# A change to a kernel

A Trainium2 kernel in raw Bass. Each change is traced through the code before it is run; then its result is given, and at the end why.

## The kernel

This version passes the check below. Parts that the changes do not touch are left out, as marked.

~~~python
import concourse.bass as bass
from concourse import mybir
from contextlib import ExitStack
NODES, EDGES = 3125, 103125
NS, NV, NREL, HID = 16, 4, 8, 32
FD = 3 * NS
EPS = 1e-5
P = 128
TILE_G = 4
GROUP = TILE_G * P
STEPS = -(-EDGES // (2 * GROUP))
GROUPS = 2 * STEPS
TILES = GROUPS * TILE_G
LO4, LO8, LO16 = 784, 392, 196
NPAD = 4 * LO4
CH = 98
C4, C8, C16 = LO4 // CH, LO8 // CH, LO16 // CH
NQ = NPAD // CH
Y1_EACH = 2 * C8
F1 = NS + 3 * NV + 1
M1 = 4 * F1
FT = NS + 3 * NV + NREL
RT = NV + FT
NW1 = (NS + NV) * NS
HALF = GROUP // 2
H1AT = 64
HROWS = FD + 1
PADS = NPAD - NODES
RING = 4
SEG_ACT = 2
LOW_ACT = 3
# ... lines 32 to 37 left out
def gnn_kernel(nc, x, dst, src, typ, attr, vec, w1, fcb, w2a, w2b, bn0, bn1, rw1, rr1, rb1, rw2, rr2, rb2,
               cst16, cst32, out):
    f32, bf16, f16, i32, f32r = mybir.dt.float32, mybir.dt.bfloat16, mybir.dt.float16, mybir.dt.int32, mybir.dt.float32r
    ALU, ACT, AX = mybir.AluOpType, mybir.ActivationFunctionType, mybir.AxisListType.X
    ds = bass.ds
    hid_d = nc.dram_tensor("hid_d", (GROUPS, 2, H1AT, HALF), f32, kind="Internal").ap()
    row_d = nc.dram_tensor("row_d", (NPAD, FT), f32, kind="Internal").ap()
    y1_d = nc.dram_tensor("y1_d", (NPAD * NREL, HID), f32, kind="Internal").ap()
    y2_d = nc.dram_tensor("y2_d", (NPAD * NREL, NS), f32, kind="Internal").ap()
    ctx = ExitStack()
    with ctx:
        def sb(name, shape, dt=f32):
            return ctx.enter_context(nc.sbuf_tensor(name, shape, dt))
        def sem(name):
            return ctx.enter_context(nc.semaphore(name))
        def sems(name):
            return [sem(f"{name}{b}") for b in range(2)]
# ... lines 55 to 59 left out
        rw1_s = sb("rw1_s", [P, 8, NREL * HID])
        rr1_s = sb("rr1_s", [P, 2, 4, HID])
        rw2_s = sb("rw2_s", [P, 4, NREL * NS])
        rr2_s = sb("rr2_s", [P, 2, 8, NS])
        ysb = sb("ysb", [P, C8 * 8 * NREL * HID])
        src_i, dst_i, typ_i = (ysb[:, m * TILES:(m + 1) * TILES].bitcast(i32) for m in range(3))
        cidx_i = sb("cidx_i", [P, TILES], i32)
        typ_f = sb("typ_f", [P, TILES])
        s_hi4, s_lo4, s_hi8, s_lo8 = (sb(n, [P, TILES]) for n in ("s_hi4", "s_lo4", "s_hi8", "s_lo8"))
        d_hi4, d_lo4, d_hi8, d_lo8 = (sb(n, [P, TILES]) for n in ("d_hi4", "d_lo4", "d_hi8", "d_lo8"))
        d_lo16, d_seg, bit = sb("d_lo16", [P, TILES]), sb("d_seg", [P, TILES]), sb("bit", [P, TILES])
        early = sb("early", [P, TILES * NREL // 2])
        vec_s = early[:, 0:3 * TILES].rearrange("p (t c) -> p t c", c=3)
        tsel = early[:, :].bitcast(bf16).rearrange("p (t r) -> p t r", r=NREL)
        sh = sb("sh", [P, TILES, 3])
        norm = sb("norm", [P, TILES])
# ... lines 76 to 106 left out
        x1t = sb("x1t", [P, LO8])
        ht = sb("ht", [P, LO4])
        lnm, lnv, lnr = sb("lnm", [CH, NQ]), sb("lnv", [CH, NQ]), sb("lnr", [CH, NQ])
        lnd = sb("lnd", [CH, NQ, NS])
        PS = ctx.enter_context(nc.psum_tensor("PS", [P, 8, 512], f32))
        ACC, HP, WP = 0, 2, 4
        COUNTS = PS[:, ACC:ACC + 2, LO8:LO8 + LO16 // 2]
        s_small, s_edge, s_x = sem("small_loaded"), sem("edge_arrays_loaded"), sem("x_rows_loaded")
# ... lines 115 to 117 left out
        s_hid, s_relu, s_hst = sem("hidden_made"), sem("hidden_rectified"), sems("hidden_stored")
        s_w = [sem(f"weights_made{n}") for n in range(2)]
        s_prod = [sem(f"products_made{n}") for n in range(2)]
        s_red = [sem(f"messages_made{n}") for n in range(4)]
        s_cast0 = [sem(f"first_part_cut{n}") for n in range(4)]
        s_cast1 = [sem(f"second_part_cut{n}") for n in range(4)]
        s_sub = [sem(f"rest_left{n}") for n in range(4)]
        s_mask = [sem(f"hi_onehot{n}") for n in range(4)]
        s_stk = [sem(f"stack_ready{n}") for n in range(4)]
        s_scat = [sem(f"group_summed{n}") for n in range(4)]
        s_u, s_t = sem("vector_products"), sem("relation_weight")
        s_pre, s_sqrt, s_rt = sem("edge_arrays_made"), sem("norm_squared"), sem("norm_rooted")
        s_edge_made, s_node, s_pe, s_act = sem("per_edge_ready"), sem("node_step"), sem("node_product"), sem("node_root")
        s_tab, s_ysb, s_out = sem("table_stored"), sem("table_rows_made"), sem("out_stored")
        s_late, s_yact, s_rest = sem("late_loaded"), sem("odd_table_rows_made"), sem("second_pass_arrays")
        s_dif, s_hold = [sem(f"distances_made{n}") for n in range(4)], sem("scalar_may_go")
        def k(col, n, rows_=P):
            return k32[0:rows_, col:col + n]
        HIGH = [(M1, K_H29, s_hi4), (P, K_H16, s_hi8), (P, K_H32, d_hi4), (P, K_H16, d_hi8)]
        LOW = [(s_lo4, LO4), (s_lo8, LO8), (d_lo4, LO4), (d_lo8, LO8)]
        MESSAGE = [F1, NS, HID, NS]
        REDUCTIONS = [3, 1, 1, 1]
        def message(n, b):
            f, before = MESSAGE[n], NV if n == 0 else 0
            return msg[b][:, 0:TILE_G * (before + f)].rearrange("p (t f) -> p t f", f=before + f)[:, :, before:]
        def parts(n, b, m):
            return part[b][:, m, 0:TILE_G * MESSAGE[n]].rearrange("p (t f) -> p t f", f=MESSAGE[n])
        def rests(n):
            return rest[:, 0:TILE_G * MESSAGE[n]].rearrange("p (t f) -> p t f", f=MESSAGE[n])
        def groups(eng, step):
            step(0, 0)
            step(1, 1)
            with eng.Fori(1, STEPS) as i:
                step(2 * i, 0)
                step(2 * i + 1, 1)
        def pipelined(eng, step):
            step(0, 0)
            step(1, 1)
            with eng.Fori(1, STEPS - 1) as i:
                step(2 * i, 0)
                step(2 * i + 1, 1)
            step(GROUPS - 2, 0)
            step(GROUPS - 1, 1)
        def ring_groups(eng, step):
            for g in range(2):
                step(g, g % 2, g % RING, g // RING + 1)
            with eng.Fori(0, (GROUPS - 2) // RING) as i:
                for m in range(2, 2 + RING):
                    step(RING * i + m, m % 2, m % RING, i + m // RING + 1)
        def ring_pipelined(eng, step):
            for g in range(2):
                step(g, g % 2, g % RING, g // RING + 1)
            with eng.Fori(0, (GROUPS - 2) // RING - 1) as i:
                for m in range(2, 2 + RING):
                    step(RING * i + m, m % 2, m % RING, i + m // RING + 1)
            for g in range(GROUPS - RING, GROUPS):
                step(g, g % 2, g % RING, g // RING + 1)
        def first(g, n=2):
            return isinstance(g, int) and g < n
        def last_group(g):
            return isinstance(g, int) and g == GROUPS - 1
        def turn(g, b):
            return g // 2 + 1 if isinstance(g, int) else (g - b) // 2 + 1
        block = ctx.enter_context(nc.Block())
        @block.sync
        def _(eng):
            eng.dma_start(vec_s, vec).then_inc(s_edge, 16)
            for t, s in ((typ_i, typ), (src_i, src), (dst_i, dst)):
                eng.dma_start(t[:, :], s).then_inc(s_edge, 16)
            for t, s in ((k16, cst16), (w1_s, w1), (fcb_s, fcb), (w2a_s[0:HROWS], w2a),
                         (w2a_s[H1AT:H1AT + HROWS], w2a), (w2b_s[0:HROWS], w2b),
                         (w2b_s[H1AT:H1AT + HROWS], w2b)):
                eng.dma_start(t[:, :], s).then_inc(s_small, 16)
            def load_late():
                for t, s in ((k32, cst32), (bn0_s, bn0), (bn1_s, bn1), (rb1_s, rb1), (rb2_s, rb2)):
                    eng.dma_start(t[:, :], s).then_inc(s_late, 16)
                xv = x.rearrange("(h c p) f -> c p h f", c=C8, p=CH)
                for c in range(C8):
                    eng.dma_start(xr[:, c, :].rearrange("p (h f) -> p h f", h=8), xv[c]).then_inc(s_x, 16)
                eng.wait_ge(s_zero, 1)
                for h in range(8):
                    eng.dma_start(rw1_s[h * NS:(h + 1) * NS, h, :], rw1).then_inc(s_blk, 16)
                    eng.dma_start(rr1_s[h * NS:(h + 1) * NS, h % 2, h // 2, :], rr1).then_inc(s_blk, 16)
                    eng.dma_start(rr2_s[(h // 2) * HID:(h // 2 + 1) * HID, h % 2, h, :], rr2).then_inc(s_blk, 16)
                for h in range(4):
                    eng.dma_start(rw2_s[h * HID:(h + 1) * HID, h, :], rw2).then_inc(s_blk, 16)
            def pass1(g, b):
                if not first(g):
                    eng.wait_ge(s_hid, g - 1)
                at = ds(g, 1) if not isinstance(g, int) else slice(g, g + 1)
                eng.dma_start(attr_s[b][:, :], attr[at, :, :].rearrange("a k n -> k (a n)")).then_inc(s_in[0][b], 16)
            groups(eng, pass1)
            load_late()
            for b in range(2):
                eng.wait_ge(s_hst[b], 32 * STEPS)
            def pass2(g, b):
                if not first(g):
                    eng.wait_ge(s_w[1], 2 * (g - 1))
                at = ds(g, 1) if not isinstance(g, int) else slice(g, g + 1)
                eng.dma_start(hid[b][:, :], hid_d[at, :, :, :].rearrange("a o k n -> (o k) (a n)")).then_inc(s_in[1][b], 16)
            eng.wait_ge(s_w[0], 2 * GROUPS)
            groups(eng, pass2)
            yd = y1_d.rearrange("(h c p r) f -> c p h (r f)", h=8, c=C8, p=CH)
            for c in range(C8):
                eng.wait_ge(s_ysb, 2 * (c + 1))
                eng.wait_ge(s_yact, 2 * (c + 1))
                eng.dma_start(yd[c], ysb[0:CH, c * 8 * NREL * HID:(c + 1) * 8 * NREL * HID]
                              .rearrange("p (h r) -> p h r", h=8)).then_inc(s_tab, 16)
            yd = y2_d.rearrange("(h c p r) f -> c p h (r f)", h=4, c=C4, p=CH)
            for c in range(C4):
                even, odd = Y1_EACH + c // 2 + 1, Y1_EACH + (c + 1) // 2
                eng.wait_ge(s_ysb, even)
                eng.wait_ge(s_yact, odd)
                eng.dma_start(yd[c], ysb[0:CH, c * 512:(c + 1) * 512].rearrange("p (h r) -> p h r", h=4))\
                   .then_inc(s_tab, 16)
            eng.wait_ge(s_node, NODE_OUT)
            ov = out.rearrange("(h c p) f -> c p h f", c=C8, p=CH)
            for c in range(C8):
                eng.dma_start(ov[c], x2[:, c, :].rearrange("p (h f) -> p h f", h=8)).then_inc(s_out, 16)
            eng.wait_ge(s_out, 16 * C8)
        @block.gpsimd
        def _(eng):
            for t in (rw1_s, rw2_s):
                eng.memset(t[:, :, :], 0.0)
            for t in (rr1_s, rr2_s):
                last = eng.memset(t[:, :, :, :], 0.0)
            last.then_inc(s_zero, 1)
            eng.wait_ge(s_zero, 1)
            def gather(n, g, idx, table, width, room=0):
                r = g % RING
                for u in range(TILE_G):
                    eng.indirect_dma_start(rows[r][:, u * (width + room) + room:(u + 1) * (width + room)], None, table,
                                           bass.IndirectOffsetOnAxis(idx[:, g * TILE_G + u:g * TILE_G + u + 1], 0))\
                       .then_inc(s_gat[n][r], 16)
            eng.wait_ge(s_edge, 64)
            for g in range(GROUPS):
                if g >= RING:
                    eng.wait_ge(s_prod[0], 2 * (g - RING + 1))
                gather(0, g, dst_i, x, NS)
            eng.wait_ge(s_prod[0], 2 * GROUPS)
            eng.wait_ge(s_tab, 16)
            for g in range(GROUPS):
                if g >= RING:
                    eng.wait_ge(s_prod[1], 2 * (g - RING + 1))
                gather(1, g, dst_i, row_d, FT, NV)
            eng.wait_ge(s_prod[1], 2 * GROUPS)
            eng.wait_ge(s_pre, 1)
            eng.wait_ge(s_tab, 16 * (1 + C8))
            for g in range(GROUPS):
                if g >= RING:
                    eng.wait_ge(s_red[2], g - RING + 1)
                gather(2, g, cidx_i, y1_d, HID)
            eng.wait_ge(s_red[2], GROUPS)
            eng.wait_ge(s_tab, 16 * (1 + C8 + C4))
            for g in range(GROUPS):
                if g >= RING:
                    eng.wait_ge(s_red[3], g - RING + 1)
                gather(3, g, cidx_i, y2_d, NS)
        @block.tensor
        def _(eng):
            mm = nc.tensor.matmul
            eng.wait_ge(s_small, 112)
            def scatter(n, g, b, cols, lo, halves):
                eng.wait_ge(s_stk[n], g + 1)
                for u in range(TILE_G):
                    for part_ in range(3):
                        for half in range(halves):
                            last = mm(PS[0:cols, ACC + half, 0:LO8], stk[b][:, part_, u * cols:(u + 1) * cols],
                                      low[b][:, u, half * LO8:(half + 1) * LO8], start=False, stop=True,
                                      skip_group_check=True)
                    if n == 0:
                        for half in range(2):
                            last = mm(COUNTS[:, half, :], dseg[b][:, u, :],
                                      dlow[b][:, u, half * (LO16 // 2):(half + 1) * (LO16 // 2)],
                                      start=False, stop=True, skip_group_check=True)
                last.then_inc(s_scat[n], 1)
            def make_hidden(g, b):
                eng.wait_ge(s_in[0][b], 16 * turn(g, b))
                if not first(g, 1):
                    eng.wait_ge(s_relu, g)
                for half in range(2):
                    at = slice(half * H1AT, half * H1AT + FD)
                    last = mm(PS[:, HP + half, 0:HALF], w1_s[at, :], attr_s[b][at, :], start=True, stop=True)
                last.then_inc(s_hid, 1)
            def make_weights(n, g, rows_, w2):
                for h in range(2):
                    if not first(g, 1):
                        eng.wait_ge(s_prod[n], 2 * g - 1 + h)
                    for u in range(2):
                        t, first_row = rows_[u]
                        at = slice(first_row, first_row + HROWS)
                        last = mm(PS[:, WP + 2 * h + u, 0:NW1], t[at, h * P:(h + 1) * P], w2[at, :],
                                  start=True, stop=True)
                    last.then_inc(s_w[n], 1)
            def step1(g, b):
                eng.wait_ge(s_relu, g + 1)
                make_weights(0, g, [(hid_e[b], 0), (hid_o[b], H1AT)], w2a_s)
                if not (isinstance(g, int) and g >= GROUPS - 2):
                    make_hidden(g + 2, b)
                if not first(g):
                    scatter(0, g - 2, b, M1, LO4, 2)
# ... lines 319 to 328 left out
            pe = [0]
            def done(ins):
                pe[0] += 1
                ins.then_inc(s_pe, 1)
            eng.wait_ge(s_late, 80)
            eng.wait_ge(s_node, 3)
# ... lines 335 to 356 left out
            def step2(g, b):
                eng.wait_ge(s_in[1][b], 16 * turn(g, b))
                make_weights(1, g, [(hid[b], H1AT), (hid[b], 0)], w2b_s)
                if not first(g):
                    scatter(1, g - 2, b, P, LO8, 1)
# ... lines 362 to 368 left out
            eng.wait_ge(s_node, NODE_BN2)
            for c in range(C8):
                last = nc.tensor.transpose(PS[0:CH, 2, c * P:(c + 1) * P], acc[:, c * CH:(c + 1) * CH], k(Q_ID, P))
            done(last)
            eng.wait_ge(s_node, NODE_X1)
            for c in range(C8):
                last = nc.tensor.transpose(PS[:, 3, c * CH:(c + 1) * CH], x1[:, c, :], k(Q_ID, CH, CH))
            done(last)
            eng.wait_ge(s_node, NODE_X1T)
            eng.wait_ge(s_blk, 16 * 28)
            for n in range(4 * C8):
                if n >= 4:
                    eng.wait_ge(s_yact if n % 2 else s_ysb, n // 2 - 1)
                done(mm(PS[0:CH, 4 + n % 4, :], x1t[:, (n // 4) * CH:(n // 4 + 1) * CH],
                        rw1_s[:, 2 * (n % 4):2 * (n % 4) + 2, :].rearrange("p h r -> p (h r)"), start=True, stop=True))
            for half in range(2):
                last = mm(PS[:, ACC + half, 0:LO8], rr1_s[:, half, :, :].rearrange("p h f -> p (h f)"), x1t[:, :],
                          start=True, stop=True, skip_group_check=True)
            last.then_inc(s_scat[2], 1)
            groups(eng, lambda g, b: scatter(2, g, b, P, LO4, 2))
            eng.wait_ge(s_act, ACT_H)
            for n in range(C4):
                eng.wait_ge(s_yact if n % 2 else s_ysb, Y1_EACH + n // 2 - 1)
                done(mm(PS[0:CH, 4 + n % 4, :], ht[:, n * CH:(n + 1) * CH], rw2_s[:, :, :].rearrange("p h r -> p (h r)"),
                        start=True, stop=True))
            for half in range(2):
                last = mm(PS[:, 2, 0:LO8], rr2_s[:, half, :, :].rearrange("p h f -> p (h f)"),
                          ht[:, half * LO8:(half + 1) * LO8], start=half == 0, stop=half == 1, skip_group_check=True)
            last.then_inc(s_scat[3], 1)
            def scatter4(g, b):
                eng.wait_ge(s_stk[3], g + 1)
                for u in range(TILE_G):
                    for part_ in range(3):
                        last = mm(PS[:, 2, 0:LO8], stk[b][:, part_, u * P:(u + 1) * P], low[b][:, u, 0:LO8],
                                  start=False, stop=True, skip_group_check=True)
                last.then_inc(s_scat[3], 1)
            groups(eng, scatter4)
            eng.wait_ge(s_node, NODE_B2)
            for c in range(C8):
                last = nc.tensor.transpose(PS[0:CH, 3, c * P:(c + 1) * P], acc[:, c * CH:(c + 1) * CH], k(Q_ID, P))
            done(last)
            assert pe[0] == PE_OUT
        @block.scalar
        def _(eng):
            act = nc.scalar.activation
            shf = sh[:, :, :].rearrange("p t c -> p (t c)")
            eng.wait_ge(s_edge, 64)
            act(shf, early[:, 0:3 * TILES], ACT.Square).then_inc(s_rt, 1)
            eng.wait_ge(s_sqrt, 2)
            act(norm[:, :], norm[:, :], ACT.Sqrt).then_inc(s_rt, 1)
            eng.wait_ge(s_small, 112)
            def tile(g, u):
                return ds(g * TILE_G + u, 1) if not isinstance(g, int) else slice(g * TILE_G + u, g * TILE_G + u + 1)
            def distances(n, g):
                cols, kcol, hi = HIGH[n]
                if not first(g, 1):
                    eng.wait_ge(s_mask[n], g)
                eng.sem_inc(s_hold, 1)
                for u in range(TILE_G):
                    last = act(dist[:, u * cols:(u + 1) * cols], k16[:, kcol:kcol + cols], ACT.Abs,
                               bias=hi[:, tile(g, u)], scale=-1.0)
                    if n == 0:
                        last = act(ddist[:, u, :], k16[:, K_IOTA:K_IOTA + LO16], ACT.Abs,
                                   bias=d_lo16[:, tile(g, u)], scale=-1.0)
                    if n == 0 and u < SEG_ACT:
                        last = act(sdist[:, u, :], k16[:, K_IOTA:K_IOTA + P], ACT.Abs,
                                   bias=d_seg[:, tile(g, u)], scale=-1.0)
                    if n == 1 and u < LOW_ACT:
                        last = act(ldist[:, u, :], k16[:, K_IOTA:K_IOTA + LO8], ACT.Abs,
                                   bias=s_lo8[:, tile(g, u)], scale=-1.0)
                last.then_inc(s_dif[n], 1)
            def masks(n, g, b):
                cols = HIGH[n][0]
                if not first(g):
                    eng.wait_ge(s_scat[n], g)
                eng.wait_ge(s_dif[n], g + 1)
                if n == 0:
                    act(dlow[b][:, :, :], ddist[:, :, :], ACT.Relu, bias=1.0, scale=-1.0)
                    act(dseg[b][:, 0:SEG_ACT, :], sdist[:, :, :], ACT.Relu, bias=1.0, scale=-1.0)
                if n == 1:
                    act(low[b][:, 0:LOW_ACT, 0:LO8], ldist[:, :, :], ACT.Relu, bias=1.0, scale=-1.0)
                act(high[b][:, 0:TILE_G * cols], dist[:, 0:TILE_G * cols], ACT.Relu, bias=1.0, scale=-1.0)\
                    .then_inc(s_mask[n], 1)
            def casts_and_masks(n, g, b):
                w = TILE_G * MESSAGE[n]
                eng.wait_ge(s_red[n], (g + 1) * REDUCTIONS[n])
                act(parts(n, b, 0), message(n, b), ACT.Copy).then_inc(s_cast0[n], 1)
                masks(n, g, b)
                eng.wait_ge(s_sub[n], 2 * g + 1)
                act(part[b][:, 1, 0:w], rest[:, 0:w], ACT.Copy).then_inc(s_cast1[n], 1)
            def behind(n, g, b):
                if not first(g, 1):
                    casts_and_masks(n, g - 1, 1 - b)
            def finish(n):
                casts_and_masks(n, GROUPS - 1, 1)
            eng.wait_ge(s_edge_made, 1)
            act(shf, shf, ACT.Copy, scale=3.0 ** 0.5).then_inc(s_rt, 1)
            def rectify(g, b):
                eng.wait_ge(s_hid, g + 1)
                if not first(g):
                    eng.wait_ge(s_hst[b], 32 * (turn(g, b) - 1))
                    eng.wait_ge(s_w[0], 2 * (g - 1))
                act(hid_e[b][:, :], PS[:, HP, 0:HALF], ACT.Relu, bias=fcb_s[:, 0:1])
                act(hid_o[b][:, :], PS[:, HP + 1, 0:HALF], ACT.Relu, bias=fcb_s[:, 1:2]).then_inc(s_relu, 1)
            def store_hidden(g, b):
                eng.wait_ge(s_relu, g + 1)
                at = ds(g, 1) if not isinstance(g, int) else slice(g, g + 1)
                eng.dma_start(hid_d[at, 0, :, :].rearrange("a k n -> k (a n)"), hid_o[b][0:H1AT, :])\
                   .then_inc(s_hst[b], 16)
                eng.dma_start(hid_d[at, 1, :, :].rearrange("a k n -> k (a n)"), hid_e[b][H1AT:P, :])\
                   .then_inc(s_hst[b], 16)
            def pass1(g, b):
                behind(0, g, b)
                ends = isinstance(g, int) and g >= GROUPS - 2
                if not ends:
                    rectify(g + 2, b)
                distances(0, g)
                if not ends:
                    store_hidden(g + 2, b)
            for b in range(2):
                rectify(b, b)
                store_hidden(b, b)
            pipelined(eng, pass1)
            finish(0)
            def root(n, value):
                eng.wait_ge(s_node, value)
                act(st[0:n, 3:4], st[0:n, 3:4], ACT.Sqrt).then_inc(s_act, 1)
            root(M1, NODE_VAR1)
            act(shf, shf, ACT.Copy, scale=3.0 ** -0.5).then_inc(s_rt, 1)
            eng.wait_ge(s_node, NODE_ROWS1)
            eng.dma_start(row_d.rearrange("(q p) f -> p q f", p=CH), r2[:, :, :]).then_inc(s_tab, 16)
            def pass2(g, b):
                behind(1, g, b)
                distances(1, g)
            eng.wait_ge(s_rest, 1)
            pipelined(eng, pass2)
            finish(1)
            root(P, NODE_VAR2)
            eng.wait_ge(s_node, NODE_LN1)
            act(lnr[:, :], lnv[:, :], ACT.Sqrt).then_inc(s_act, 1)
            y1v = ysb[0:CH, :].rearrange("p (n m) -> p n m", m=512)
            def odd_rows(count, before):
                for n in range(1, count, 2):
                    eng.wait_ge(s_pe, before + n + 1)
                    act(y1v[:, n, :], PS[0:CH, 4 + n % 4, :], ACT.Copy).then_inc(s_yact, 1)
            odd_rows(4 * C8, 9)
            def relational(n):
                def step(g, b):
                    behind(n, g, b)
                    distances(n, g)
                pipelined(eng, step)
                finish(n)
            relational(2)
            eng.wait_ge(s_scat[2], 1 + GROUPS)
            for half in range(2):
                last = act(ht[:, half * LO8:(half + 1) * LO8], PS[:, ACC + half, 0:LO8], ACT.Relu, bias=rb1_s[:, 0:1])
            last.then_inc(s_act, 1)
            eng.wait_ge(s_tab, 16 * (1 + C8))
            odd_rows(C4, 9 + 4 * C8)
            relational(3)
            eng.wait_ge(s_node, NODE_LN2)
            act(lnr[:, :], lnv[:, :], ACT.Sqrt).then_inc(s_act, 1)
            eng.wait_ge(s_tab, 16 * (1 + C8 + C4))
        @block.vector
        def _(eng):
            v = nc.vector
            node = [0]
            def link(ins):
                node[0] += 1
                ins.then_inc(s_node, 1)
                eng.wait_ge(s_node, node[0])
            def at(name, value):
                assert node[0] == value, (name, node[0])
            link(v.memset(zeros[:, :], 0.0))
            for b in range(2):
                last = v.memset(msg[b][:, :], 1.0)
            link(last)
            eng.wait_ge(s_edge, 64)
            chain = [0]
            def step(ins):
                chain[0] += 1
                ins.then_inc(s_sqrt, 1)
                eng.wait_ge(s_sqrt, chain[0])
            step(v.tensor_copy(typ_f[:, :], typ_i[:, :]))
            eng.wait_ge(s_rt, 1)
            step(v.tensor_reduce(norm[:, :], sh[:, :, :], AX, ALU.add))
            def split4(i, hi4, lo4):
                step(v.tensor_copy(lo4[:, :], i[:, :]))
                step(v.tensor_scalar(hi4[:, :], lo4[:, :], float(LO4), None, ALU.is_ge))
                for m in (2, 3):
                    step(v.scalar_tensor_tensor(hi4[:, :], lo4[:, :], float(m * LO4), hi4[:, :], ALU.is_ge, ALU.add))
                step(v.scalar_tensor_tensor(lo4[:, :], hi4[:, :], -float(LO4), lo4[:, :], ALU.mult, ALU.add))
            def split8(hi4, lo4, hi8, lo8):
                step(v.tensor_scalar(bit[:, :], lo4[:, :], float(LO8), None, ALU.is_ge))
                step(v.scalar_tensor_tensor(hi8[:, :], hi4[:, :], 2.0, bit[:, :], ALU.mult, ALU.add))
                step(v.scalar_tensor_tensor(lo8[:, :], bit[:, :], -float(LO8), lo4[:, :], ALU.mult, ALU.add))
            split4(src_i, s_hi4, s_lo4)
            eng.wait_ge(s_rt, 2)
            step(v.tensor_scalar(norm[:, :], norm[:, :], 1e-12, None, ALU.add))
            step(v.reciprocal(norm[:, :], norm[:, :]))
            step(v.tensor_tensor(sh[:, :, :], vec_s, norm[:, :].unsqueeze(2).broadcast_to([P, TILES, 3]), ALU.mult))
            split4(dst_i, d_hi4, d_lo4)
            split8(d_hi4, d_lo4, d_hi8, d_lo8)
            step(v.tensor_scalar(bit[:, :], d_lo8[:, :], float(LO16), None, ALU.is_ge))
            step(v.scalar_tensor_tensor(d_lo16[:, :], bit[:, :], -float(LO16), d_lo8[:, :], ALU.mult, ALU.add))
            step(v.scalar_tensor_tensor(d_seg[:, :], d_hi8[:, :], 2.0, bit[:, :], ALU.mult, ALU.add))
            v.scalar_tensor_tensor(d_seg[:, :], d_seg[:, :], float(NREL), typ_f[:, :], ALU.mult, ALU.add)\
             .then_inc(s_edge_made, 1)
            eng.wait_ge(s_edge_made, 1)
            def later_arrays():
                split8(s_hi4, s_lo4, s_hi8, s_lo8)
                v.tensor_tensor(tsel, k16[:, K_IOTA:K_IOTA + NREL].unsqueeze(1).broadcast_to([P, TILES, NREL]),
                                typ_f[:, :].unsqueeze(2).broadcast_to([P, TILES, NREL]), ALU.is_equal)\
                 .then_inc(s_rest, 1)
                step(v.tensor_copy(bit[:, :], src_i[:, :]))
                step(v.scalar_tensor_tensor(bit[:, :], bit[:, :], float(NREL), typ_f[:, :], ALU.mult, ALU.add))
                v.tensor_copy(cidx_i[:, :], bit[:, :]).then_inc(s_pre, 1)
                eng.wait_ge(s_rest, 1)
            eng.wait_ge(s_small, 112)
            eng.wait_ge(s_rt, 3)
            def tile(g, u):
                return ds(g * TILE_G + u, 1) if not isinstance(g, int) else slice(g * TILE_G + u, g * TILE_G + u + 1)
            def tiles(g):
                return ds(g * TILE_G, TILE_G) if not isinstance(g, int) else slice(g * TILE_G, (g + 1) * TILE_G)
            def first_rest(n, g, b):
                eng.wait_ge(s_cast0[n], g + 1)
                v.tensor_tensor(rests(n), message(n, b), parts(n, b, 0), ALU.subtract).then_inc(s_sub[n], 1)
            def second_rest(n, g, b):
                if not first(g):
                    eng.wait_ge(s_scat[n], g)
                lo, width = LOW[n]
                for u in range(TILE_G):
                    if n == 0 and u >= SEG_ACT:
# ... lines 602 to 607 left out
                eng.wait_ge(s_cast1[n], g + 1)
                v.tensor_tensor(part[b][:, 2, 0:w], rest[:, 0:w], part[b][:, 1, 0:w], ALU.subtract).then_inc(s_sub[n], 1)
            def stack(n, g, b, parts_=range(3)):
                f, w = MESSAGE[n], TILE_G * MESSAGE[n]
# ... lines 612 to 623 left out
            def finish(n):
                first_rest(n, GROUPS - 1, 1)
                second_rest(n, GROUPS - 1, 1)
                stack(n, GROUPS - 1, 1)
            def products(n, g, h, x_in, nj, ni):
                eng.wait_ge(s_w[n], 2 * g + 1 + h)
                v.tensor_tensor(prod[:, h, :].rearrange("p (t j i) -> p t j i", t=2, j=nj),
                                PS[:, WP + 2 * h:WP + 2 * h + 2, 0:NW1].rearrange("p t (j i) -> p t j i", j=nj),
                                x_in[:, 2 * h:2 * h + 2, :].unsqueeze(2).broadcast_to([P, 2, nj, ni]),
                                ALU.mult).then_inc(s_prod[n], 1)
            def pass1(g, b, r, k_):
                if not first(g, 1):
# ... lines 636 to 643 left out
                for h in range(2):
                    eng.wait_ge(s_prod[0], 2 * g + 1 + h)
                    pv = prod[:, h, :].rearrange("p (t j i) -> p t j i", t=2, j=NV + NS)
                    v.tensor_reduce(mv[:, 2 * h:2 * h + 2, 0:NV + NS], pv, AX, ALU.add).then_inc(s_red[0], 1)
                if not first(g, 1):
                    stack(0, g - 1, 1 - b, [0])
                eng.wait_ge(s_red[0], 3 * g + 2)
                v.tensor_tensor(mv[:, :, NV + NS:NV + NS + 3 * NV].rearrange("p t (j c) -> p t j c", c=3),
                                mv[:, :, 0:NV].unsqueeze(3).broadcast_to([P, TILE_G, NV, 3]),
                                sh[:, tiles(g), :].unsqueeze(2).broadcast_to([P, TILE_G, NV, 3]),
                                ALU.mult).then_inc(s_red[0], 1)
                if not first(g, 1):
                    stack(0, g - 1, 1 - b, [1, 2])
# ... lines 657 to 660 left out
            link(v.tensor_copy(acc[0:M1, :].rearrange("p (a n) -> p a n", a=2), PS[0:M1, ACC:ACC + 2, 0:LO8]))
            eng.wait_ge(s_pe, 1)
            link(v.tensor_scalar(rec[0:M1, :].rearrange("p (a n) -> p a n", a=2), PS[0:M1, HP:HP + 2, 0:LO8], 1.0, None,
                                 ALU.max))
            link(v.reciprocal(rec[0:M1, :], rec[0:M1, :]))
            link(v.scalar_tensor_tensor(acc[0:M1, :], acc[0:M1, :], NS ** -0.5, rec[0:M1, :], ALU.mult, ALU.mult))
            def batch_norm(n, width, bank_sum, pe_sum, pad_col, only, bn, n_act):
                def clear_pads():
                    link(v.tensor_scalar(acc[0:n, width - PADS:width], acc[0:n, width - PADS:width],
                                         k(pad_col, 1, n), None, ALU.mult))
                clear_pads()
                link(v.tensor_reduce(st[0:n, 0:1], acc[0:n, 0:width], AX, ALU.add))
                yield
                eng.wait_ge(s_pe, pe_sum)
                if only is None:
                    link(v.tensor_scalar(st[0:n, 1:2], PS[0:n, 5, 0:1], 1.0 / NODES, None, ALU.mult))
# ... lines 677 to 682 left out
                yield
                eng.wait_ge(s_pe, pe_sum + 1)
                link(v.tensor_scalar(st[0:n, 3:4], PS[0:n, 6, 0:1], 1.0 / NODES, EPS, ALU.mult, ALU.add))
                yield
# ... lines 687 to 692 left out
            for name, value in (("sum", NODE_SUM1), ("sq", NODE_SQ1), ("var", NODE_VAR1), ("bn", NODE_BN1)):
                next(stage)
                at(name, value)
                if name == "sum":
                    link(v.tensor_scalar(cdt[:, :].rearrange("p (a n) -> p a n", a=2), COUNTS, 1.0, None, ALU.max))
                    link(v.reciprocal(cdt[:, :], cdt[:, :]))
            eng.wait_ge(s_pe, 5)
            r2v = r2[:, :, 0:FT - NREL].rearrange("p (h c) f -> p c h f", h=4)
            for c in range(C4):
                link(v.tensor_copy(r2v[:, c], PS[0:CH, c // 4, (c % 4) * M1:(c % 4 + 1) * M1]
                                   .rearrange("p (h f) -> p h f", h=4)[:, :, 0:F1 - 1]))
            r2c = r2[:, :, FT - NREL:FT].rearrange("p (h c) f -> p c h f", h=16)
            for c in range(C16):
                link(v.tensor_copy(r2c[:, c], PS[0:CH, 2, c * P:(c + 1) * P].rearrange("p (h f) -> p h f", h=16)))
            link(v.tensor_copy(rec[:, 0:LO8], PS[:, 7, 0:LO8]))
            at("rows1", NODE_ROWS1)
            later_arrays()
            eng.wait_ge(s_rt, 4)
            def gathered2(g, r, k_):
                eng.wait_ge(s_gat[1][r], 16 * TILE_G * k_)
                rv = rows[r][:, :].rearrange("p (t f) -> p t f", f=RT)
                v.tensor_tensor(uvec[:, :, :, :], rv[:, :, NV + NS:NV + NS + 3 * NV].rearrange("p t (j c) -> p t j c", c=3),
                                sh[:, tiles(g), :].unsqueeze(2).broadcast_to([P, TILE_G, NV, 3]), ALU.mult).then_inc(s_u, 1)
                v.tensor_tensor(tval[:, :, :], tsel[:, tiles(g), :], rv[:, :, RT - NREL:RT], ALU.mult).then_inc(s_t, 1)
            def gathered2_sums(g, r):
                rv = rows[r][:, :].rearrange("p (t f) -> p t f", f=RT)
                eng.wait_ge(s_u, 2 * g + 1)
                v.tensor_reduce(rv[:, :, 0:NV], uvec[:, :, :, :], AX, ALU.add).then_inc(s_u, 1)
                eng.wait_ge(s_t, 2 * g + 1)
                v.tensor_reduce(we[:, tiles(g)], tval[:, :, :], AX, ALU.add).then_inc(s_t, 1)
            def pass2(g, b, r, k_):
                if not first(g, 1):
# ... lines 725 to 756 left out
            def layer_norm(bank, plus, to, n_act):
# ... lines 758 to 772 left out
                yield
            eng.wait_ge(s_pe, 8)
            eng.wait_ge(s_x, 16 * C8)
            stage = layer_norm(2, xr, x1, 3)
            next(stage)
            at("ln1", NODE_LN1)
            next(stage)
            at("x1", NODE_X1)
            eng.wait_ge(s_pe, 9)
            link(v.tensor_copy(x1t[:, :], PS[:, 3, 0:LO8]))
            at("x1t", NODE_X1T)
            y1v = ysb[0:CH, :].rearrange("p (n m) -> p n m", m=512)
            for n in range(0, 4 * C8, 2):
                eng.wait_ge(s_pe, 10 + n)
                v.tensor_copy(y1v[:, n, :], PS[0:CH, 4 + n % 4, :]).then_inc(s_ysb, 1)
            def relational(n):
                f = MESSAGE[n]
                def step(g, b, r, k_):
                    eng.wait_ge(s_gat[n][r], 16 * TILE_G * k_)
                    v.tensor_tensor(msg[b][:, 0:TILE_G * f].rearrange("p (t f) -> p t f", f=f),
                                    rows[r][:, 0:TILE_G * f].rearrange("p (t f) -> p t f", f=f),
                                    we[:, tiles(g)].unsqueeze(2).broadcast_to([P, TILE_G, f]), ALU.mult).then_inc(s_red[n], 1)
                    if not first(g, 1):
                        first_rest(n, g - 1, 1 - b)
                        second_rest(n, g - 1, 1 - b)
                        stack(n, g - 1, 1 - b)
                ring_groups(eng, step)
                finish(n)
            relational(2)
            eng.wait_ge(s_tab, 16 * (1 + C8))
            for n in range(0, C4, 2):
                eng.wait_ge(s_pe, 10 + 4 * C8 + n)
                v.tensor_copy(y1v[:, n, :], PS[0:CH, 4 + n % 4, :]).then_inc(s_ysb, 1)
            relational(3)
            eng.wait_ge(s_scat[3], 1 + GROUPS)
            link(v.tensor_scalar(acc[:, 0:LO8], PS[:, 2, 0:LO8], rb2_s[:, 0:1], None, ALU.add))
            at("b2", NODE_B2)
            eng.wait_ge(s_pe, PE_OUT)
            stage = layer_norm(3, x1, x2, 5)
            next(stage)
            at("ln2", NODE_LN2)
            next(stage)
            at("out", NODE_OUT)
NODE_SUM1 = 8
NODE_SQ1 = NODE_SUM1 + 2 + 5
NODE_VAR1 = NODE_SQ1 + 1
NODE_BN1 = NODE_VAR1 + 3
NODE_ROWS1 = NODE_BN1 + C4 + C16 + 1
NODE_SUM2 = NODE_ROWS1 + 3
NODE_SQ2 = NODE_SUM2 + 5
# ... lines 823 to 825 left out
NODE_X1 = NODE_LN1 + 2
NODE_X1T = NODE_X1 + 1
NODE_B2 = NODE_X1T + 1
NODE_LN2 = NODE_B2 + 7
NODE_OUT = NODE_LN2 + 2
ACT_H = 4
PE_OUT = 9 + 4 * C8 + C4 + 1
def _constants(np):
    row = np.concatenate([np.arange(LO4), np.repeat(np.arange(4), F1), np.repeat(np.arange(4), HID),
                          np.repeat(np.arange(8), NS)])
    c16 = np.ascontiguousarray(np.broadcast_to(row.astype(np.float16), (P, K_END)))
    c32 = np.zeros((P, Q_END), np.float32)
    q, m = np.arange(M1)[:, None], np.arange(M1)[None, :]
    qf, mf = q % F1, m % F1
    c32[:, Q_ID:Q_ID + P] = np.eye(P)
    c32[:M1, Q_CNT:Q_CNT + M1] = (qf == F1 - 1) & (q // F1 == m // F1)
    c32[:M1, Q_SUM:Q_SUM + M1] = qf == mf
    both = (qf >= NS) & (mf >= NS) & (qf < F1 - 1) & (mf < F1 - 1) & ((qf - NS) // 3 == (mf - NS) // 3)
    c32[:M1, Q_SQ:Q_SQ + M1] = np.where(qf < NS, qf == mf, both / 3)
    wide = np.arange(P)[None, :]
    for b in range(2):
        c32[:M1, Q_B0 + b * P:Q_B0 + (b + 1) * P] = (qf == F1 - 1) & (wide // NS == 2 * (q // F1) + b)
    c32[:, Q_S16:Q_S16 + P] = np.arange(P)[:, None] % NS == wide % NS
    c32[:M1, Q_PAD4] = np.arange(M1) // F1 < 3
    c32[:M1, Q_ISS] = np.arange(M1) % F1 < NS
    c32[:, Q_PAD8] = np.arange(P) // NS < 7
    return c16, c32
def kernel(**inputs):
# ... lines 854 to 858 left out
    def edges(v, fill):
        full = np.full((slots,) + v.shape[1:], fill, v.dtype)
        full[:EDGES] = v
        return np.ascontiguousarray(full.reshape((TILES, P) + v.shape[1:]).swapaxes(0, 1))
# ... lines 863 to 877 left out
    def weights(n):
        w = np.concatenate([a[f"L0_gnn_fc{n}_w2"], a[f"L0_gnn_fc{n}_b2"][None]])
        s, v = w[:, :NS * NS].reshape(HROWS, NS, NS), w[:, NS * NS:]
        if n == 0:
            w = np.concatenate([v.reshape(HROWS, NS, NV), s], 2)
        else:
            w = np.concatenate([v.reshape(HROWS, NV, NS), s], 1)
        return np.ascontiguousarray(w.transpose(0, 2, 1).reshape(HROWS, NW1))
# ... lines 886 to 888 left out
    bn1 = np.tile(np.stack([a["L0_gnn_bn1_gs"], a["L0_gnn_bn1_bs"]], 1), (8, 1))
    c16, c32 = _constants(np)
    arrays = {
# ... lines 892 to 895 left out
        "rr1": a["L1_gnn_root1"], "rb1": np.tile(a["L1_gnn_b1"], 4)[:, None],
        "rw2": np.ascontiguousarray(a["L1_gnn_W2"].transpose(1, 0, 2).reshape(HID, NREL * NS)),
        "rr2": a["L1_gnn_root2"], "rb2": np.tile(a["L1_gnn_b2"], 8)[:, None], "cst16": c16, "cst32": c32,
# ... lines 899 to 901 left out
    args = [nc.dram_tensor(n, v.shape, mybir.dt.from_np(v.dtype), kind="ExternalInput").ap() for n, v in arrays.items()]
    out = nc.dram_tensor("out", (NPAD, NS), mybir.dt.float32, kind="ExternalOutput").ap()
# ... lines 904 to 907 left out
~~~

## The check

Each version is built for the chip and then run in the instruction-level simulator with its race detector on. The run must end, and the outputs must be finite and agree with the reference within bounds. A version can fail by a data race, a semaphore race, a deadlock, NaN or inf, wrong values, a read of memory that it has not written, or a refusal by the build. The simulator fills memory that was never written with NaN and refuses most reads of bytes that still belong to an earlier tile. The race detector takes semaphore waits and drains, with what follows from them, as order. Queue order serves between TensorE's matmuls and transposes, except in the row-tile case below; on another engine it does not order a compute instruction's write after an earlier compute instruction's read, whatever the distance. It also counts as data races, when nothing orders them, two engines on one PSUM bank and 32-partition quadrant, reads included; two matmuls from different row tiles of one tiling mode into one bank and quadrant; and two Pool instructions in which different Q7 cores both read or both write the same 16 partitions, the cores being counted from each operand's start partition. A wait on an engine's compute instruction covers its earlier compute instructions. Most reads of SBUF or PSUM bytes last written under another tensor's name are refused, padding included.

## Change 1, to the kernel above

~~~diff
--- before.py
+++ after.py
@@ -129,6 +129,7 @@
         s_pre, s_sqrt, s_rt = sem("edge_arrays_made"), sem("norm_squared"), sem("norm_rooted")
         s_edge_made, s_node, s_pe, s_act = sem("per_edge_ready"), sem("node_step"), sem("node_product"), sem("node_root")
         s_tab, s_ysb, s_out = sem("table_stored"), sem("table_rows_made"), sem("out_stored")
+        s_vec, s_dwin = sem("vectors_loaded"), sem("target_windows_made")
         s_late, s_yact, s_rest = sem("late_loaded"), sem("odd_table_rows_made"), sem("second_pass_arrays")
         s_dif, s_hold = [sem(f"distances_made{n}") for n in range(4)], sem("scalar_may_go")
         def k(col, n, rows_=P):
@@ -181,9 +182,9 @@
         block = ctx.enter_context(nc.Block())
         @block.sync
         def _(eng):
-            eng.dma_start(vec_s, vec).then_inc(s_edge, 16)
-            for t, s in ((typ_i, typ), (src_i, src), (dst_i, dst)):
+            for t, s in ((dst_i, dst), (src_i, src), (typ_i, typ)):
                 eng.dma_start(t[:, :], s).then_inc(s_edge, 16)
+            eng.dma_start(vec_s, vec).then_inc(s_vec, 16)
             for t, s in ((k16, cst16), (w1_s, w1), (fcb_s, fcb), (w2a_s[0:HROWS], w2a),
                          (w2a_s[H1AT:H1AT + HROWS], w2a), (w2b_s[0:HROWS], w2b),
                          (w2b_s[H1AT:H1AT + HROWS], w2b)):
@@ -225,9 +226,8 @@
                               .rearrange("p (h r) -> p h r", h=8)).then_inc(s_tab, 16)
             yd = y2_d.rearrange("(h c p r) f -> c p h (r f)", h=4, c=C4, p=CH)
             for c in range(C4):
-                even, odd = Y1_EACH + c // 2 + 1, Y1_EACH + (c + 1) // 2
-                eng.wait_ge(s_ysb, even)
-                eng.wait_ge(s_yact, odd)
+                eng.wait_ge(s_ysb, Y1_EACH + 2 * (c // 4 + 1))
+                eng.wait_ge(s_yact, Y1_EACH + 2 * (c // 4 + 1))
                 eng.dma_start(yd[c], ysb[0:CH, c * 512:(c + 1) * 512].rearrange("p (h r) -> p h r", h=4))\
                    .then_inc(s_tab, 16)
             eng.wait_ge(s_node, NODE_OUT)
@@ -249,7 +249,7 @@
                     eng.indirect_dma_start(rows[r][:, u * (width + room) + room:(u + 1) * (width + room)], None, table,
                                            bass.IndirectOffsetOnAxis(idx[:, g * TILE_G + u:g * TILE_G + u + 1], 0))\
                        .then_inc(s_gat[n][r], 16)
-            eng.wait_ge(s_edge, 64)
+            eng.wait_ge(s_edge, 48)
             for g in range(GROUPS):
                 if g >= RING:
                     eng.wait_ge(s_prod[0], 2 * (g - RING + 1))
@@ -379,18 +379,27 @@
             for n in range(4 * C8):
                 if n >= 4:
                     eng.wait_ge(s_yact if n % 2 else s_ysb, n // 2 - 1)
-                done(mm(PS[0:CH, 4 + n % 4, :], x1t[:, (n // 4) * CH:(n // 4 + 1) * CH],
-                        rw1_s[:, 2 * (n % 4):2 * (n % 4) + 2, :].rearrange("p h r -> p (h r)"), start=True, stop=True))
+                q = n % 4
+                done(mm(PS[0:CH, 4 + q, :], x1t[q * HID:(q + 1) * HID, (n // 4) * CH:(n // 4 + 1) * CH],
+                        rw1_s[q * HID:(q + 1) * HID, 2 * q:2 * q + 2, :].rearrange("p h r -> p (h r)"),
+                        start=True, stop=True))
             for half in range(2):
                 last = mm(PS[:, ACC + half, 0:LO8], rr1_s[:, half, :, :].rearrange("p h f -> p (h f)"), x1t[:, :],
                           start=True, stop=True, skip_group_check=True)
             last.then_inc(s_scat[2], 1)
             groups(eng, lambda g, b: scatter(2, g, b, P, LO4, 2))
             eng.wait_ge(s_act, ACT_H)
-            for n in range(C4):
-                eng.wait_ge(s_yact if n % 2 else s_ysb, Y1_EACH + n // 2 - 1)
-                done(mm(PS[0:CH, 4 + n % 4, :], ht[:, n * CH:(n + 1) * CH], rw2_s[:, :, :].rearrange("p h r -> p (h r)"),
-                        start=True, stop=True))
+            eng.wait_ge(s_ysb, Y1_EACH)
+            eng.wait_ge(s_yact, Y1_EACH)
+            for half in range(2):
+                for n in range(4):
+                    for h in range(4):
+                        at, c = slice(h * HID, (h + 1) * HID), 4 * half + n
+                        last = mm(PS[0:CH, Y2_BANK[half] + h, n * P:(n + 1) * P], ht[at, c * CH:(c + 1) * CH], rw2_s[at, h, :],
+                                  start=True, stop=True)
+                done(last)
+            eng.wait_ge(s_ysb, Y1_EACH + 4)
+            eng.wait_ge(s_yact, Y1_EACH + 4)
             for half in range(2):
                 last = mm(PS[:, 2, 0:LO8], rr2_s[:, half, :, :].rearrange("p h f -> p (h f)"),
                           ht[:, half * LO8:(half + 1) * LO8], start=half == 0, stop=half == 1, skip_group_check=True)
@@ -412,10 +421,8 @@
         def _(eng):
             act = nc.scalar.activation
             shf = sh[:, :, :].rearrange("p t c -> p (t c)")
-            eng.wait_ge(s_edge, 64)
+            eng.wait_ge(s_vec, 16)
             act(shf, early[:, 0:3 * TILES], ACT.Square).then_inc(s_rt, 1)
-            eng.wait_ge(s_sqrt, 2)
-            act(norm[:, :], norm[:, :], ACT.Sqrt).then_inc(s_rt, 1)
             eng.wait_ge(s_small, 112)
             def tile(g, u):
                 return ds(g * TILE_G + u, 1) if not isinstance(g, int) else slice(g * TILE_G + u, g * TILE_G + u + 1)
@@ -461,8 +468,6 @@
                     casts_and_masks(n, g - 1, 1 - b)
             def finish(n):
                 casts_and_masks(n, GROUPS - 1, 1)
-            eng.wait_ge(s_edge_made, 1)
-            act(shf, shf, ACT.Copy, scale=3.0 ** 0.5).then_inc(s_rt, 1)
             def rectify(g, b):
                 eng.wait_ge(s_hid, g + 1)
                 if not first(g):
@@ -488,6 +493,9 @@
             for b in range(2):
                 rectify(b, b)
                 store_hidden(b, b)
+            eng.wait_ge(s_sqrt, SQUARED)
+            act(norm[:, :], norm[:, :], ACT.Sqrt).then_inc(s_rt, 1)
+            eng.wait_ge(s_edge_made, 1)
             pipelined(eng, pass1)
             finish(0)
             def root(n, value):
@@ -507,24 +515,27 @@
             eng.wait_ge(s_node, NODE_LN1)
             act(lnr[:, :], lnv[:, :], ACT.Sqrt).then_inc(s_act, 1)
             y1v = ysb[0:CH, :].rearrange("p (n m) -> p n m", m=512)
-            def odd_rows(count, before):
-                for n in range(1, count, 2):
-                    eng.wait_ge(s_pe, before + n + 1)
-                    act(y1v[:, n, :], PS[0:CH, 4 + n % 4, :], ACT.Copy).then_inc(s_yact, 1)
-            odd_rows(4 * C8, 9)
+            for n in range(1, 4 * C8, 2):
+                eng.wait_ge(s_pe, 10 + n)
+                act(y1v[:, n, :], PS[0:CH, 4 + n % 4, :], ACT.Copy).then_inc(s_yact, 1)
             def relational(n):
                 def step(g, b):
                     behind(n, g, b)
                     distances(n, g)
                 pipelined(eng, step)
                 finish(n)
+            eng.wait_ge(s_dwin, 1)
             relational(2)
             eng.wait_ge(s_scat[2], 1 + GROUPS)
             for half in range(2):
                 last = act(ht[:, half * LO8:(half + 1) * LO8], PS[:, ACC + half, 0:LO8], ACT.Relu, bias=rb1_s[:, 0:1])
             last.then_inc(s_act, 1)
             eng.wait_ge(s_tab, 16 * (1 + C8))
-            odd_rows(C4, 9 + 4 * C8)
+            for half in range(2):
+                eng.wait_ge(s_pe, 10 + 4 * C8 + half)
+                for h in (1, 3):
+                    act(y1v[:, 4 * half:4 * half + 4, h * P:(h + 1) * P],
+                        PS[0:CH, Y2_BANK[half] + h, :].rearrange("p (c r) -> p c r", c=4), ACT.Copy).then_inc(s_yact, 1)
             relational(3)
             eng.wait_ge(s_node, NODE_LN2)
             act(lnr[:, :], lnv[:, :], ACT.Sqrt).then_inc(s_act, 1)
@@ -543,38 +554,43 @@
             for b in range(2):
                 last = v.memset(msg[b][:, :], 1.0)
             link(last)
-            eng.wait_ge(s_edge, 64)
+            eng.wait_ge(s_edge, 48)
             chain = [0]
             def step(ins):
                 chain[0] += 1
                 ins.then_inc(s_sqrt, 1)
                 eng.wait_ge(s_sqrt, chain[0])
-            step(v.tensor_copy(typ_f[:, :], typ_i[:, :]))
-            eng.wait_ge(s_rt, 1)
-            step(v.tensor_reduce(norm[:, :], sh[:, :, :], AX, ALU.add))
-            def split4(i, hi4, lo4):
-                step(v.tensor_copy(lo4[:, :], i[:, :]))
-                step(v.tensor_scalar(hi4[:, :], lo4[:, :], float(LO4), None, ALU.is_ge))
-                for m in (2, 3):
-                    step(v.scalar_tensor_tensor(hi4[:, :], lo4[:, :], float(m * LO4), hi4[:, :], ALU.is_ge, ALU.add))
-                step(v.scalar_tensor_tensor(lo4[:, :], hi4[:, :], -float(LO4), lo4[:, :], ALU.mult, ALU.add))
+            def windows(n_lo, hi, width):
+                step(v.tensor_scalar(hi[:, :], n_lo[:, :], 1.0 / width, 0.5 / width - 0.5, ALU.mult, ALU.add))
+                step(v.tensor_scalar(hi[:, :], hi[:, :], WHOLE, None, ALU.add))
+                step(v.tensor_scalar(hi[:, :], hi[:, :], -WHOLE, None, ALU.add))
+                step(v.scalar_tensor_tensor(n_lo[:, :], hi[:, :], -float(width), n_lo[:, :], ALU.mult, ALU.add))
             def split8(hi4, lo4, hi8, lo8):
                 step(v.tensor_scalar(bit[:, :], lo4[:, :], float(LO8), None, ALU.is_ge))
                 step(v.scalar_tensor_tensor(hi8[:, :], hi4[:, :], 2.0, bit[:, :], ALU.mult, ALU.add))
                 step(v.scalar_tensor_tensor(lo8[:, :], bit[:, :], -float(LO8), lo4[:, :], ALU.mult, ALU.add))
-            split4(src_i, s_hi4, s_lo4)
+            step(v.tensor_copy(s_lo4[:, :], src_i[:, :]))
+            windows(s_lo4, s_hi4, LO4)
+            step(v.tensor_copy(typ_f[:, :], typ_i[:, :]))
+            step(v.tensor_copy(d_lo16[:, :], dst_i[:, :]))
+            windows(d_lo16, bit, LO16)
+            v.scalar_tensor_tensor(d_seg[:, :], bit[:, :], float(NREL), typ_f[:, :], ALU.mult, ALU.add)\
+             .then_inc(s_edge_made, 1)
+            eng.wait_ge(s_rt, 1)
+            step(v.tensor_reduce(norm[:, :], sh[:, :, :], AX, ALU.add))
+            assert chain[0] == SQUARED
             eng.wait_ge(s_rt, 2)
             step(v.tensor_scalar(norm[:, :], norm[:, :], 1e-12, None, ALU.add))
             step(v.reciprocal(norm[:, :], norm[:, :]))
-            step(v.tensor_tensor(sh[:, :, :], vec_s, norm[:, :].unsqueeze(2).broadcast_to([P, TILES, 3]), ALU.mult))
-            split4(dst_i, d_hi4, d_lo4)
-            split8(d_hi4, d_lo4, d_hi8, d_lo8)
-            step(v.tensor_scalar(bit[:, :], d_lo8[:, :], float(LO16), None, ALU.is_ge))
-            step(v.scalar_tensor_tensor(d_lo16[:, :], bit[:, :], -float(LO16), d_lo8[:, :], ALU.mult, ALU.add))
-            step(v.scalar_tensor_tensor(d_seg[:, :], d_hi8[:, :], 2.0, bit[:, :], ALU.mult, ALU.add))
-            v.scalar_tensor_tensor(d_seg[:, :], d_seg[:, :], float(NREL), typ_f[:, :], ALU.mult, ALU.add)\
-             .then_inc(s_edge_made, 1)
+            step(v.scalar_tensor_tensor(sh[:, :, :], vec_s, 3.0 ** 0.5,
+                                        norm[:, :].unsqueeze(2).broadcast_to([P, TILES, 3]), ALU.mult, ALU.mult))
             eng.wait_ge(s_edge_made, 1)
+            def target_windows():
+                step(v.tensor_tensor(bit[:, :], d_seg[:, :], typ_f[:, :], ALU.subtract))
+                step(v.scalar_tensor_tensor(d_lo4[:, :], bit[:, :], LO16 / NREL, d_lo16[:, :], ALU.mult, ALU.add))
+                windows(d_lo4, d_hi4, LO4)
+                split8(d_hi4, d_lo4, d_hi8, d_lo8)
+                eng.sem_inc(s_dwin, 1)
             def later_arrays():
                 split8(s_hi4, s_lo4, s_hi8, s_lo8)
                 v.tensor_tensor(tsel, k16[:, K_IOTA:K_IOTA + NREL].unsqueeze(1).broadcast_to([P, TILES, NREL]),
@@ -585,7 +601,6 @@
                 v.tensor_copy(cidx_i[:, :], bit[:, :]).then_inc(s_pre, 1)
                 eng.wait_ge(s_rest, 1)
             eng.wait_ge(s_small, 112)
-            eng.wait_ge(s_rt, 3)
             def tile(g, u):
                 return ds(g * TILE_G + u, 1) if not isinstance(g, int) else slice(g * TILE_G + u, g * TILE_G + u + 1)
             def tiles(g):
@@ -707,7 +722,7 @@
             link(v.tensor_copy(rec[:, 0:LO8], PS[:, 7, 0:LO8]))
             at("rows1", NODE_ROWS1)
             later_arrays()
-            eng.wait_ge(s_rt, 4)
+            eng.wait_ge(s_rt, 3)
             def gathered2(g, r, k_):
                 eng.wait_ge(s_gat[1][r], 16 * TILE_G * k_)
                 rv = rows[r][:, :].rearrange("p (t f) -> p t f", f=RT)
@@ -785,6 +800,7 @@
             for n in range(0, 4 * C8, 2):
                 eng.wait_ge(s_pe, 10 + n)
                 v.tensor_copy(y1v[:, n, :], PS[0:CH, 4 + n % 4, :]).then_inc(s_ysb, 1)
+            target_windows()
             def relational(n):
                 f = MESSAGE[n]
                 def step(g, b, r, k_):
@@ -800,9 +816,11 @@
                 finish(n)
             relational(2)
             eng.wait_ge(s_tab, 16 * (1 + C8))
-            for n in range(0, C4, 2):
-                eng.wait_ge(s_pe, 10 + 4 * C8 + n)
-                v.tensor_copy(y1v[:, n, :], PS[0:CH, 4 + n % 4, :]).then_inc(s_ysb, 1)
+            for half in range(2):
+                eng.wait_ge(s_pe, 10 + 4 * C8 + half)
+                for h in (0, 2):
+                    v.tensor_copy(y1v[:, 4 * half:4 * half + 4, h * P:(h + 1) * P],
+                                  PS[0:CH, Y2_BANK[half] + h, :].rearrange("p (c r) -> p c r", c=4)).then_inc(s_ysb, 1)
             relational(3)
             eng.wait_ge(s_scat[3], 1 + GROUPS)
             link(v.tensor_scalar(acc[:, 0:LO8], PS[:, 2, 0:LO8], rb2_s[:, 0:1], None, ALU.add))
@@ -829,7 +847,10 @@
 NODE_LN2 = NODE_B2 + 7
 NODE_OUT = NODE_LN2 + 2
 ACT_H = 4
-PE_OUT = 9 + 4 * C8 + C4 + 1
+SQUARED = 12
+WHOLE = 12582912.0
+PE_OUT = 9 + 4 * C8 + 2 + 1
+Y2_BANK = (4, 0)
 def _constants(np):
     row = np.concatenate([np.arange(LO4), np.repeat(np.arange(4), F1), np.repeat(np.arange(4), HID),
                           np.repeat(np.arange(8), NS)])
~~~

### Trace

1. Diff, hunk by hunk.
 - New semaphores `s_vec` and `s_dwin`.
 - Sync: `dst_i`, `src_i`, `typ_i` count on `s_edge`; `vec_s` counts on `s_vec`.
 - Sync, y2 stores: thresholds become `Y1_EACH + 2 * (c // 4 + 1)`.
 - Pool: first gather waits 48.
 - Tensor: table 1 products take 32 rows each into banks 4..7. Table 2 products become 32 small matmuls into banks 4..7, then 0..3, with one `s_pe` per half, and two waits before `rr2_s`.
 - Scalar: Square waits `s_vec`; Sqrt moves behind two `rectify`/`store_hidden`; the sqrt(3) Copy goes; `s_dwin` wait; table 2 evacuations take bank-wise odd `h`.
 - Vector: `windows` replaces `split4`; new order of arrays; `sh` takes the factor; `target_windows` runs after the table 1 copies; `s_rt` waits renumbered; table 2 evacuations take even `h`.
 - Constants: `SQUARED = 12`, `WHOLE`, `PE_OUT`, `Y2_BANK`.

2. Loads. Three DMAs give exactly 48 on `s_edge`, so 48 means all have landed for Vector and Pool. Does anyone read `vec_s` without `s_vec`? Scalar's Square follows `wait_ge(s_vec, 16)`. Vector's read in the `sh` instruction comes after `eng.wait_ge(s_rt, 1)`, which Square raises after that wait. Order follows transitively. `tsel`, which shares `early`, is written in `later_arrays`, after the stepped `sh` instruction and after `s_rt` 1. Closed.

3. The `s_sqrt` count. Copy to `s_lo4`: 1. `windows`: 4, to 5. `typ_f`: 6. `d_lo16` copy: 7. `windows`: 11. `d_seg` raises `s_edge_made`, not `s_sqrt`. Reduce: 12 = `SQUARED`. Scalar's Sqrt on `norm` waits 12, and Vector waits `s_rt` 2 before touching `norm`.

4. Can the move of Sqrt close a cycle? Before it, Scalar needs `s_hid` 1 and 2, which the tensor prologue (left out in part) makes; `make_hidden(1)` needs only `s_relu` 1, raised by `rectify(0)`. `rectify` of 0 and 1 skips the `s_hst` and `s_w` waits through `first(g)`. `store_hidden` waits `s_relu` 1 and 2, its own. Vector up to the reduce needs only `s_edge` and `s_rt` 1, raised before that. Tensor's first `make_weights` needs no Vector product. No cycle.

5. Removed waits. The Scalar Copy with sqrt(3) read and wrote `sh`; both it and `wait_ge(s_rt, 3)` are gone. Scalar now raises `s_rt` by Square, Sqrt and the `3.0 ** -0.5` Copy: 3, and Vector waits 3 after `later_arrays`. That Copy runs after `root(M1, NODE_VAR1)`, hence after a Vector link later than the `sh` write and pass 1 reads. Scalar's `distances(0, ...)` reads `s_hi4`, `d_lo16`, `d_seg`; all are covered by `s_edge_made` 1, whose instruction follows stepped ones. The sqrt(3) factor is applied in `scalar_tensor_tensor(sh, vec_s, 3.0 ** 0.5, norm..., mult, mult)`, the same value up to rounding. Both inputs are SBUF from partition 0 and [P, 808, 3], legal.

6. Does `windows` give floors? It forms x/w + 0.5/w - 0.5. At x = m*w this is m - 0.5 + 0.5/w; at x = m*w + w - 1 it is m + 0.5 - 0.5/w. For w = 784 the margin is 0.00064 at values up to 4; for w = 196 it is 0.0026 at up to 16. fp32 error near 1e-6 is far smaller. Adding 12582912 = 1.5 * 2^23, where fp32 spacing is 1, and storing to fp32 rounds to the integer; the next instruction takes it off exactly. x = 0 gives -0.499, hence 0. The remainder is exact. The fill for padding edges is left out; any index valid for the gathers lies below 3136 and gets the old result.

7. `target_windows`: `bit` = `d_seg` - `typ_f` = 8*seg; times `LO16 / NREL` = 24.5 gives 196*seg; plus `d_lo16` is dst exactly. It reads no `dst_i`, so `ysb`, already overwritten by table 1 rows, does not matter. Is its write of `bit` ordered after the read in `v.tensor_copy(cidx_i..., bit)`? Vector queue order would not do. Vector later waits for its own instructions, for example `eng.wait_ge(s_u, 2 * g + 1)` in `gathered2_sums` and the `link` waits such as the `x1t` copy; those cover earlier instructions. Every step is waited on before `eng.sem_inc(s_dwin, 1)`, and Scalar waits it before `relational(2)`, where `d_hi4` is first read. `d_hi8` and `d_lo8` are used for n = 3. The printed readers for n = 0 and 1 use source arrays only; `second_rest` is partly left out.

8. Table 1. n = 0: q = 0, rows 0..31 and slots 0, 1. n = 5: q = 1, rows 32..63, slots 2, 3, bank 5. n = 15: q = 3, rows 96..127, slots 6, 7, bank 7. `rw1_s` slot h is nonzero only on rows 16h..16h+15, so slots 2q and 2q+1 live wholly in rows 32q..32q+31; the memset zeros inside stay. Do row tiles meet in one bank? Bank 4+q always gets row tile q. The bank reuse waits are unchanged (n = 4 waits `s_ysb` 1). Start partitions 0/32/64/96 are allowed for row tiles by the Trainium skill's tensor engine page; output 98 partitions by 512 fp32 is one bank.

9. Table 2. `ht` rows 32h with `rw2_s[at, h, :]` (128 columns) is exactly the nonzero block. half 0, n = 0: banks 4..7, columns 0..127. half 0, n = 3: columns 384..511. half 1, n = 3: c = 7, columns 686..783 of `ht`, banks 0..3. Each bank again sees only row tile h within a half. Each `start=True` clears bits of the bank, not data, as the Trainium skill's PSUM page states, so the earlier n columns survive; nothing accumulates there.

10. Who still uses those banks? Banks 4..7: waits `s_ysb` 8 and `s_yact` 8 cover all 16 table 1 evacuations (`Y1_EACH` = 8). Banks 0, 1: Scalar's `ht` reads raise `s_act` to 4 (two roots, one `lnr`, this), which Tensor waits for. Bank 2: the layer norm's reads precede the `NODE_X1T` wait through links. Bank 3: the `x1t` copy is that link. While Tensor writes banks 0..3, Vector and Scalar read banks 4, 6 and 5, 7. Then they read 0, 2 and 1, 3 apart.

11. Bank 2 next takes `rr2_s` with K = 128. Tensor waits `s_ysb` 12 and `s_yact` 12, that is, all eight table 2 evacuations. Its first matmul clears and overwrites, the second adds. The final transposes into bank 3 come later still.

12. Counts. `s_pe`: 9 + 16 = 25, then 26 and 27; readers wait 26 + half. `PE_OUT` = 28 fits the final `done`. Waiting for the last matmul of a half covers the other row tiles, since matmuls complete in program order.

13. Evacuation. `y1v[:, 4*half:4*half+4, h*P:(h+1)*P]` from bank `(c r)` places chunk c, block h at `ysb` column 512c + 128h, which is what the y2 store reads with h = 4. Stores c = 0..3 wait 10 and 10, c = 4..7 wait 12 and 12: every half raises each semaphore by 2. Both writers wait `s_tab` 80 before overwriting table 1 rows; y2 stores cannot raise `s_tab` before both engines passed it. Progress holds: none of these waits depends on the later `rr2_s`.

14. Weighing. The riskiest new access is the half 1 write into banks 0..3, closed by `eng.wait_ge(s_act, ACT_H)` and, for banks 2 and 3, by the `NODE_X1T` wait. The reused `bit` is second, closed by Vector's self-waits in pass 2. No fault is left in the printed lines; some doubt rests on left-out lines and builder rules for 32-row tiles. Forecast: the version passes.

Verdict before the run: it passes the check (chance of passing: 86 in 100).

### Result

The version passed the check.

## Why change 1 passed

A near version failed with a data race:

~~~text
PsumBankConflict: PSUM bank conflict (core 0): DVE READ(PS) and the earlier PE WRITE(PS) both use PSUM bank 4, partitions 0-31, and nothing orders them: the earlier instruction is PE instruction #15816 and engine DVE is only synchronized with PE instructions through #15807.
Prior Instruction I-11307 :  PE Matmult out=[dt.float32@PS_set+2432:[[4096, 98], [1, 128]]] in=[dt.float32@rw2_s_set:[[512, 32], [1, 128]], dt.float32@ht_set+294:[[784, 32], [1, 98]]] start_tensor_calc=True stop_tensor_calc=True tile_size=(32, 128) tile_position=(0, 0) 
[cut]
~~~

From that version to this one (the hunks that bear on the fault; one other is left out):

~~~diff
--- before.py
+++ after.py
@@ -393,12 +392,13 @@
             eng.wait_ge(s_ysb, Y1_EACH)
             eng.wait_ge(s_yact, Y1_EACH)
-            for n in range(C4):
-                if n >= 4:
-                    eng.wait_ge(s_yact if n % 2 else s_ysb, Y1_EACH + n // 2 - 1)
-                for h in range(4):
-                    at = slice(h * HID, (h + 1) * HID)
-                    last = mm(PS[0:CH, 4 + h, (n % 4) * P:(n % 4 + 1) * P], ht[at, n * CH:(n + 1) * CH], rw2_s[at, h, :],
-                              start=True, stop=True)
+            for half in range(2):
+                for n in range(4):
+                    for h in range(4):
+                        at, c = slice(h * HID, (h + 1) * HID), 4 * half + n
+                        last = mm(PS[0:CH, Y2_BANK[half] + h, n * P:(n + 1) * P], ht[at, c * CH:(c + 1) * CH], rw2_s[at, h, :],
+                                  start=True, stop=True)
                 done(last)
+            eng.wait_ge(s_ysb, Y1_EACH + 4)
+            eng.wait_ge(s_yact, Y1_EACH + 4)
             for half in range(2):
                 last = mm(PS[:, 2, 0:LO8], rr2_s[:, half, :, :].rearrange("p h f -> p (h f)"),
@@ -532,8 +532,9 @@
             last.then_inc(s_act, 1)
             eng.wait_ge(s_tab, 16 * (1 + C8))
-            for n in range(1, C4, 2):
-                eng.wait_ge(s_pe, 10 + 4 * C8 + n)
-                act(y1v[:, n, :].rearrange("p (h r) -> p h r", h=4), PS[0:CH, 4:8, (n % 4) * P:(n % 4 + 1) * P],
-                    ACT.Copy).then_inc(s_yact, 1)
+            for half in range(2):
+                eng.wait_ge(s_pe, 10 + 4 * C8 + half)
+                for h in (1, 3):
+                    act(y1v[:, 4 * half:4 * half + 4, h * P:(h + 1) * P],
+                        PS[0:CH, Y2_BANK[half] + h, :].rearrange("p (c r) -> p c r", c=4), ACT.Copy).then_inc(s_yact, 1)
             relational(3)
             eng.wait_ge(s_node, NODE_LN2)
@@ -816,8 +817,9 @@
             relational(2)
             eng.wait_ge(s_tab, 16 * (1 + C8))
-            for n in range(0, C4, 2):
-                eng.wait_ge(s_pe, 10 + 4 * C8 + n)
-                v.tensor_copy(y1v[:, n, :].rearrange("p (h r) -> p h r", h=4),
-                              PS[0:CH, 4:8, (n % 4) * P:(n % 4 + 1) * P]).then_inc(s_ysb, 1)
+            for half in range(2):
+                eng.wait_ge(s_pe, 10 + 4 * C8 + half)
+                for h in (0, 2):
+                    v.tensor_copy(y1v[:, 4 * half:4 * half + 4, h * P:(h + 1) * P],
+                                  PS[0:CH, Y2_BANK[half] + h, :].rearrange("p (c r) -> p c r", c=4)).then_inc(s_ysb, 1)
             relational(3)
             eng.wait_ge(s_scat[3], 1 + GROUPS)
@@ -848,5 +850,6 @@
 SQUARED = 12
 WHOLE = 12582912.0
-PE_OUT = 9 + 4 * C8 + C4 + 1
+PE_OUT = 9 + 4 * C8 + 2 + 1
+Y2_BANK = (4, 0)
 def _constants(np):
     row = np.concatenate([np.arange(LO4), np.repeat(np.arange(4), F1), np.repeat(np.arange(4), HID),
~~~

The easiest place to break is table 2, where Tensor may still be writing a PSUM bank that Vector or Scalar is already reading. Here one `done(last)` closes four chunks. Half 0 fills banks 4 to 7, and half 1 goes to banks 0 to 3 through `Y2_BANK = (4, 0)`. The readers wait for `10 + 4 * C8 + half`, that is 26 and 27, so Tensor has left a half's banks before they are read. Vector takes `h in (0, 2)` and Scalar `h in (1, 3)`, so the two never share a bank. `eng.wait_ge(s_ysb, Y1_EACH + 4)` guards bank 2 before the `rr2_s` products.

The near version signalled after each chunk, but every chunk wrote all four banks 4 to 7. The named write starts at 2432 = 4 * 512 + 384 and reads `ht` at 294 = 3 * 98: chunk 3, h = 0, bank 4. Vector was synchronized only through #15807. With four matmuls per chunk, #15816 is nine later, so the read was likely chunk 0's copy. Disjoint columns do not help. The rule, in the check and in the Trainium skill's PSUM page, is bank and 32-partition quadrant. The Vector and Scalar reads of `PS[0:CH, 4:8, ...]` also shared banks; whether the checker reports that pair is not run.

The trace in hindsight. Steps 10 to 12 decide it: disjoint banks per half and per reader, and counts 26, 27 and 28.

Step 4 is false twice. "needs only `s_relu` 1": `make_hidden(1)` also waits for `s_in[0][1]` at 16, which Sync's `pass1(1)` raises without a wait of its own. "needs only `s_edge` and `s_rt` 1": Vector also waits on its own `s_node` and `s_sqrt`. Neither closes a cycle.

Step 7 is false where it says that the printed readers for n = 0 and 1 "use source arrays only": `distances(0, ...)` reads `d_lo16` and `d_seg`, as step 5 itself says. Both are ready by `s_edge_made`, and `target_windows` only reads them, so the pass does not hang on it.

Step 4 leans on the partly unseen tensor prologue, step 6 on the unseen edge fill, step 7 on the partly unseen `second_rest`, and step 10's bank 2 on the unseen `layer_norm`. The pass settles these for the check, along with the builder's acceptance of 32-row tiles. It settles nothing about the chip.

To carry over. When a change makes several matmul outputs share PSUM banks, check for each completion signal on which Vector or Scalar reads them that Tensor writes none of the signalled banks again, in the 32-partition quadrants read, until they are read, and that Vector and Scalar read different banks or quadrants unless something orders the two reads; disjoint columns do not separate them.
